# A change to a kernel

A Trainium2 kernel in raw Bass. Each change is traced through the code before it is run; then its result is given, and at the end why.

## The inputs

From the reference program:

~~~python
kernel_name = 'mk_gnn_resnorm_d2_gnn_r64_6af5fe'
~~~

The reference program's inputs, by name, type and shape:

~~~text
x: float32 [512, 128]
src: int32 [16896]
dst: int32 [16896]
edge_type_3: int32 [16896]
edge_weight: float32 [16896]
L0_gnn_conv1_wih: float32 [512, 128]
L0_gnn_conv1_whh: float32 [512, 128]
L0_gnn_conv1_bih: float32 [512]
L0_gnn_conv1_bhh: float32 [512]
L0_gnn_conv1_wl: float32 [128, 128]
L0_gnn_conv1_bl: float32 [128]
L0_gnn_conv1_wr: float32 [128, 128]
L0_gnn_conv2_wih: float32 [512, 128]
L0_gnn_conv2_whh: float32 [512, 128]
L0_gnn_conv2_bih: float32 [512]
L0_gnn_conv2_bhh: float32 [512]
L0_gnn_conv2_wl: float32 [128, 128]
L0_gnn_conv2_bl: float32 [128]
L0_gnn_conv2_wr: float32 [128, 128]
L1_gnn_weight: float32 [3, 128, 128]
~~~

## The kernel

This version passes the check below. Parts that the changes do not touch are left out, as marked.

~~~python
from contextlib import ExitStack
import numpy as np
import concourse.bass as bass
from concourse import mybir
F32 = mybir.dt.float32
F16 = mybir.dt.float16
I32 = mybir.dt.int32
ACT = mybir.ActivationFunctionType
ALU = mybir.AluOpType
P = 128
H_SCALE = 2.0 ** 8
W_SCALE = 2.0 ** 7
G_SCALE = H_SCALE * W_SCALE
X_SCALE = 2.0 ** 4
WX_SCALE = G_SCALE / X_SCALE
EPS = 1e-5
LO = 32
WARM = 9
DIRECT = (1, 2, 12)
HALF = 21
BY_ONEHOT = (0,) + DIRECT + (HALF,)
BUILT = (2, 3, 4, 0, 1)
SPREAD = {1: 3, 2: 4, 4: 0, 5: 1}
GATE_I, GATE_F, GATE_G, GATE_O = range(4)
BANKS = ((GATE_I, GATE_F), (GATE_G, GATE_O))
def build_program(nc, x, src, rel, turned_x, direct_rows, step_columns, src_cols, rel_cols, dst_cols, norm_cols,
                  bias_columns, bias_rows, turned_wih, turned_whh, turned_lin, bl, rgcn_w, out):
    N, C = x.shape
    E = src.shape[0]
    T = E // N
    NR = rgcn_w.shape[0]
    K = N // P
    G = 4 * C
    HN = N // 2
    XS = len(BY_ONEHOT)
    DEEP = 5
    SLOTS = DEEP * K
    fetched = [(l, t) for l in range(2) for t in range(1, T) if t not in DIRECT]
    def gathered_tiles(t):
        return range(K // 2, K) if t == HALF else range(K)
    def picked_half(t, h):
        return t in BY_ONEHOT[:-1] or (t == HALF and h == 0)
    def picked_nodes(e):
        return slice(0, HN if BY_ONEHOT[e] == HALF else N)
    def rows_count(turn, k):
        return sum(k in gathered_tiles(t) for u, (_, t) in enumerate(fetched[:turn + 1]) if u % DEEP == turn % DEEP)
    TILES = E // P
    NM = 12
    GR = NM // 2
    BLOCKS = TILES // NM + 1
    SIZES = (GR,) + (NM,) * (BLOCKS - 2) + (TILES - GR - NM * (BLOCKS - 2),)
    ENDS = ((0, GR),) + ((0, GR, NM),) * (BLOCKS - 2) + ((0, 4, 6),)
    PE_TILES = (6, 5, 4, 5, 4, 5, 4, 5, 4, 5, 5, 4)
    NPE, NG = max(PE_TILES), max(size - by_pe for size, by_pe in zip(SIZES, PE_TILES))
    FIRST = tuple(sum(SIZES[:c]) for c in range(BLOCKS))
    PE_FIRST = tuple(sum(PE_TILES[:c]) for c in range(BLOCKS + 1))
    PT = PE_FIRST[BLOCKS]
    GT = TILES - PT
    PICK_BLOCKS = (0, 5, 9, BLOCKS)
    PICK_PIECES = (3, 4, 1)
    AHEAD = 4
    assert C == P and len(PE_TILES) == BLOCKS and N == G and NM <= SLOTS
    gate_table = [nc.dram_tensor(f"gate_table{l}", (N, G), F32, kind="Internal").ap() for l in range(2)]
    msg_table = nc.dram_tensor("msg_table", (N, NR * C), F32, kind="Internal").ap()
    msg_rows = msg_table.rearrange("n (r c) -> (n r) c", c=C)
    code_table = nc.dram_tensor("code_table", (PT, P), F16, kind="Internal").ap()
    with ExitStack() as ctx:
        early, recurrent_only = ctx.enter_context(ExitStack()), ctx.enter_context(ExitStack())
        def sb_early(name, shape, dt):
            return early.enter_context(nc.sbuf_tensor(name, shape, dt))
        def sb_recurrent(name, shape, dt):
            return recurrent_only.enter_context(nc.sbuf_tensor(name, shape, dt))
        def sb(name, shape, dt):
            return ctx.enter_context(nc.sbuf_tensor(name, shape, dt))
        def sem(name):
            return ctx.enter_context(nc.semaphore(name))
        def pair(name):
            return [sem(f"{name}_{h}") for h in range(2)]
        gates = ctx.enter_context(nc.psum_tensor("gates", [P, 2, 2, 2 * HN], F32))
        work = ctx.enter_context(nc.psum_tensor("work", [P, 4, 512], F32))
# ... lines 81 to 88 left out
        sum_bank = [work[:, b, 0:HN] for b in (3, 2)]
# ... lines 90 to 100 left out
        msg_hi = sb("msg_hi", [P, AHEAD, GR, C], F16)
# ... lines 102 to 117 left out
        msg_lo = sb("msg_lo", [P, AHEAD, GR, C], F16)
# ... lines 119 to 122 left out
        x2 = sb("x2", [P, K, C], F32)
        yT = sb("yT", [P, N], F32)
        aggT = sb("aggT", [P, N], F32)
# ... lines 126 to 146 left out
        ident = sb("ident", [P, P], F32)
# ... lines 148 to 163 left out
        def x_rows(e, k):
            return rows[:, (DEEP - 1) * K + k, e * C:(e + 1) * C]
# ... lines 166 to 170 left out
        mean_var = sb("mean_var", [P, K, 2], F32)
        eps_col = sb("eps_col", [P, 1], F32)
        std = sb("std", [P, K], F32)
        rstd = sb("rstd", [P, K], F32)
# ... lines 175 to 178 left out
        dst_onehot = [rows[:, s // 2, s % 2 * (G // 2):(s % 2 + 1) * (G // 2)].bitcast(F16) for s in range(2 * NM)]
        code = sb("code", [P, PT * P], F16)
        result = sb("result", [P, K, C], F32)
# ... lines 182 to 243 left out
        ln = sem("ln")
        ln_std = sem("ln_std")
# ... lines 246 to 255 left out
        x2_lo_ready = sem("x2_lo_ready")
        rgcn_hi_ready = sem("rgcn_hi_ready")
        rgcn_lo_ready = sem("rgcn_lo_ready")
        scales_ready = sem("scales_ready")
        x2_picked = sem("x2_picked")
        picked_taken = sem("picked_taken")
        multiplied = sem("multiplied")
        first_relation = sem("first_relation")
        second_relation = sem("second_relation")
        relations_added = sem("relations_added")
        edge_rows_in = [[sem(f"edge_rows_in{b}_{n}") for n in range(NG)] for b in range(2)]
        pick_onehot_ready = sem("pick_onehot_ready")
        msg_free = sem("msg_free")
        rows_taken = sem("rows_taken")
        msg_hi_ready = sem("msg_hi_ready")
        msg_lo_ready = sem("msg_lo_ready")
        onehot_ready = sem("onehot_ready")
        aggT_ready = sem("aggT_ready")
        agg_turned = sem("agg_turned")
        result_ready = sem("result_ready")
        result_stored = sem("result_stored")
        def tiles_of(c):
            return [(True, n) for n in range(PE_TILES[c])] + [(False, n) for n in range(SIZES[c] - PE_TILES[c])]
        def pool_first(c):
            return FIRST[c] - PE_FIRST[c]
        def edge_column(c, m):
            by_pe, n = tiles_of(c)[m]
            column = PE_FIRST[c] + n if by_pe else PT + pool_first(c) + n
            return slice(column, column + 1)
        def slot_fills(c, n):
            return sum(SIZES[b] - PE_TILES[b] > n for b in range(c % 2, c + 1, 2))
        def pick_region(c):
            region = sum(c >= b for b in PICK_BLOCKS[1:])
            return region, PE_FIRST[c] - PE_FIRST[PICK_BLOCKS[region]]
        def pick_parts(c):
            half = (PE_TILES[c] + 1) // 2
            return (0, half), (half, PE_TILES[c])
        product_bank = [gate_bank[0], gate_bank[1], work[:, 0, :], work[:, 2, :], work[:, 3, :], gate_bank[2]]
        def product_banks(c):
            return product_bank if c + 1 < BLOCKS else [*product_bank[:3], gate_bank[2]]
        def relation(c, n, r):
            return product_banks(c)[n][:, r * C:(r + 1) * C]
        def groups():
            return [(k, *group) for k, group in enumerate((c, first, end) for c, ends in enumerate(ENDS)
                                                          for first, end in zip(ends, ends[1:]))]
        def apart(t):
            return 3 <= t < T - 1
        def gate_place(t, h, gate):
            if gate == GATE_O and apart(t):
                return o_bank[h]
            b, q = divmod(sum(BANKS, ()).index(gate), 2)
            return gates[:, h, b, q * HN:(q + 1) * HN]
        def steps_apart(l, t):
            return sum(apart(u) for u in range(T)) * l + sum(apart(u) for u in range(t + 1))
        def table_owner(k):
            return 0 if k in (0, 3) else 1
        def pickings(l, e):
            return e - 1 if l == 0 else XS - 2 + e + 1
        def x_part_bank(l, e, part):
            return pick_pair.get((l, e), (work[:, 0, :], work[:, 1, :]))[part]
        def steps_done(l, t):
            return l * T + t + 1
        def store_half(engine, h):
            engine.wait_ge(result_ready, 2 * (h + 1))
            engine.dma_start(out[h * HN:(h + 1) * HN, :].rearrange("(k p) c -> p k c", p=P),
                             result[:, 2 * h:2 * (h + 1), :]).then_inc(result_stored, 16)
        block = ctx.enter_context(nc.Block())
        @block.sync
        def _(sp):
            def store_chunk(l, k):
                sp.wait_ge(table_taken[table_owner(k)], l * (K // 2) + k // 2 + 1)
                sp.dma_start(gate_table[l][k * P:(k + 1) * P, :], table_sb[:, k, :]).then_inc(table_stored, 16)
            sp.dma_start(src_steps[:, 0:2, :], step_columns[:, 0:2, :]).then_inc(src_first_loaded, 16)
            sp.dma_start(bias_in[:, :, :], bias_rows).then_inc(bias_loaded, 16)
            sp.dma_start(src_direct[:, :], direct_rows).then_inc(src_rows_loaded, 16)
            sp.dma_start(bias_in_cols[:, :, :, :], bias_columns).then_inc(cols_loaded, 16)
            sp.dma_start(src_steps[:, 2:, :], step_columns[:, 2:, :]).then_inc(src_loaded, 16)
            sp.wait_ge(x_loaded, 16)
            sp.dma_start(whhT[0][:, :], turned_whh[0]).then_inc(whh_loaded[0], 16)
            for k in range(K):
                store_chunk(0, k)
            sp.dma_start(lin_in[:, :, :], turned_lin).then_inc(lin_loaded, 16)
            sp.dma_start(wihT[1][:, :], turned_wih[1]).then_inc(wih_loaded[1], 16)
            sp.dma_start(whhT[1][:, :], turned_whh[1]).then_inc(whh_loaded[1], 16)
            sp.dma_start(bl1_col[:, :], bl[0].rearrange("(p a) -> p a", a=1)).then_inc(bl_loaded, 16)
            sp.dma_start(bl2_col[:, :], bl[1].rearrange("(p a) -> p a", a=1)).then_inc(bl_loaded, 16)
            sp.dma_start(bl2_rows[:, :], bl[1].partition_broadcast(P)).then_inc(bl_loaded, 16)
            sp.dma_start(rgcn_sb[:, :, :], rgcn_w.rearrange("r i o -> i r o")).then_inc(rgcn_loaded, 16)
            sp.dma_start(src_tiles[:, :], src[0:PT * P].rearrange("(t p) -> t p", p=P)).then_inc(edges_loaded, 16)
            for buf, a in ((rel_picked, rel_cols[:, 0:PT]), (src_edges, src_cols[:, PT:]), (rel_edges, rel_cols[:, PT:]),
                           (dst_edges, dst_cols), (norm_edges, norm_cols)):
                sp.dma_start(buf[:, :], a).then_inc(edges_loaded, 16)
            sp.wait_ge(code_computed, 1)
            sp.dma_start(code_table, code_tiles[:, :]).then_inc(code_stored, 16)
            sp.wait_ge(code_stored, 16)
            for c in range(BLOCKS):
                sp.wait_ge(h_full_ready[0], T // 4 + 2 * c)
                sp.dma_start(code[:, PE_FIRST[c] * P:PE_FIRST[c + 1] * P],
                             code_table[PE_FIRST[c]:PE_FIRST[c + 1], :].rearrange("t p -> (t p)").partition_broadcast(P)
                             ).then_inc(code_loaded, 16)
            for k in range(K):
                store_chunk(1, k)
            for k in range(K):
                sp.wait_ge(msg_taken[k % 2], k // 2 + 1)
                sp.dma_start(msg_table[k * P:(k + 1) * P, :], table2_sb[:, k, :]).then_inc(msg_stored, 16)
            store_half(sp, 0)
            sp.wait_ge(result_stored, 32)
        @block.gpsimd
        def _(pool):
            pool.memset(ident[:, :], 0.0).then_inc(ident_ready, 1)
            pool.wait_ge(ident_ready, 1)
            pool.affine_select(out=ident[:, :], in_=ident[:, :], compare_op=ALU.not_equal, fill=1.0, base=0,
                               pattern=[[-1, P]], channel_multiplier=1).then_inc(ident_ready, 1)
            pool.iota(node_iota_i[:, :], pattern=[[1, N]], base=0, channel_multiplier=0).then_inc(iota_ready, 1)
            pool.iota(block_iota_i[:, :], pattern=[[P, K]], base=0, channel_multiplier=1).then_inc(iota_ready, 1)
            pool.wait_ge(iota_ready, 2)
            pool.tensor_copy(block_iota[:, :], block_iota_i[:, :]).then_inc(iota_ready, 1)
            pool.memset(eps_col[:, :], EPS).then_inc(eps_ready, 1)
            pool.wait_ge(src_first_loaded, 16)
            for e in range(2):
                for k in range(K):
                    pool.indirect_dma_start(
                        x_rows(e, k), None, x,
                        bass.IndirectOffsetOnAxis(src_steps[:, e, k:k + 1], axis=0)
                        ).then_inc(x_rows_in[e][k], 16)
            pool.wait_ge(src_loaded, 16)
            for turn, (l, t) in enumerate(fetched):
                j = turn % DEEP
                if turn == 0 or fetched[turn - 1][0] != l:
                    pool.wait_ge(table_stored, 16 * K * (l + 1))
                if turn == DEEP - 1:
                    pool.wait_ge(rows_turned, 4)
                if turn >= DEEP:
                    pool.wait_ge(gates1[1], steps_done(*fetched[turn - DEEP]))
                for k in gathered_tiles(t):
                    pool.indirect_dma_start(
                        rows[:, j * K + k, :], None, gate_table[l],
                        bass.IndirectOffsetOnAxis(src_steps[:, t, k:k + 1], axis=0)
                        ).then_inc(rows_in[j * K + k], 16)
            pool.wait_ge(edge_ready, 2)
            pool.wait_ge(msg_stored, 16 * K)
            for c in range(BLOCKS):
                for n in range(SIZES[c] - PE_TILES[c]):
                    if c >= 3:
                        pool.wait_ge(rows_taken, pool_first(c - 2) + min(n + 1, SIZES[c - 2] - PE_TILES[c - 2]))
                    pool.indirect_dma_start(
                        edge_rows[:, c % 2, n, :], None, msg_rows,
                        bass.IndirectOffsetOnAxis(msg_index[:, pool_first(c) + n:pool_first(c) + n + 1], axis=0)
                        ).then_inc(edge_rows_in[c % 2][n], 16)
        @block.scalar
        def _(act):
# ... lines 407 to 410 left out
            def high_of_wih(l):
                act.wait_ge(wih_loaded[l], 16)
                act.activation(wih_hi[l][:, :], wihT[l][:, :], ACT.Copy, scale=WX_SCALE).then_inc(wih_hi_ready, 1)
            def high_of_x(half, nodes):
                act.activation(x_hi[:, half, :].rearrange("p k c -> p (k c)"), nodes, ACT.Copy, scale=X_SCALE
                               ).then_inc(x_hi_ready, 1)
            def take_x(l, e):
                act.wait_ge(x_gathered[0], pickings(l, e))
                act.activation(xg_hi[:, e % 2, picked_nodes(e)], x_part_bank(l, e, 0)[:, picked_nodes(e)], ACT.Copy
                               ).then_inc(xg_hi_ready, 1)
            def table_part(l, k):
                act.wait_ge(projected, l * K + k + 1)
                act.activation(table_sb[:, k, :], table_bank[l][k], ACT.Copy, scale=G_SCALE).then_inc(table_taken[0], 1)
            def take_src(e):
                act.wait_ge(src_spread, BUILT.index(e) + 1)
                act.activation(src_direct16[:, e, :], src_bank[e], ACT.Copy).then_inc(src_taken, 1)
            def high_of_rows(e, h):
                act.wait_ge(rows_turned, 2 * e + h + 1)
                act.activation(xg_hi[:, e, h * HN:(h + 1) * HN], row_bank[e][h], ACT.Copy, scale=X_SCALE
                               ).then_inc(rows_hi_ready, 1)
# ... lines 431 to 440 left out
            def tanh_of_cell(h, counted):
                act.wait_ge(c_ready[h], counted)
                act.activation(tanh_c[:, h, :], cell[:, h, :], ACT.Tanh).then_inc(tanh_ready[h], 1)
            def high_of_h(h, counted):
                act.wait_ge(h_full_ready[h], counted)
                act.activation(h_hi[:, h, :], h_full[:, h, :], ACT.Copy).then_inc(h_hi_ready[h], 1)
            def gates_i_f(h, counted):
                act.wait_ge(gates0[h], counted)
                act.activation(act_if[:, h, :], gates[:, h, 0, :], ACT.Sigmoid, scale=1 / G_SCALE).then_inc(if_ready[h], 1)
            def biased_i_f(l, h, counted, wanted):
                act.wait_ge(gates0[h], counted)
                for gate in wanted:
                    ins = act.activation(act_if[:, h, gate * HN:(gate + 1) * HN], gates[:, h, 0, gate * HN:(gate + 1) * HN],
                                         ACT.Sigmoid, scale=1 / G_SCALE, bias=bias_cols[:, l, gate:gate + 1])
                ins.then_inc(if_ready[h], 1)
            def gate_g(h, counted, bias):
                act.wait_ge(gates1[h], counted)
                act.activation(act_g[:, h, :], gates[:, h, 1, 0:HN], ACT.Tanh, scale=1 / G_SCALE, bias=bias
                               ).then_inc(g_ready[h], 1)
            def gate_o(l, t, h, bias):
                if apart(t):
                    act.wait_ge(gates_o[h], steps_apart(l, t))
                act.activation(act_o[:, h, :], gate_place(t, h, GATE_O), ACT.Sigmoid, scale=1 / G_SCALE, bias=bias
                               ).then_inc(o_ready[h], 1)
            act.wait_ge(cols_ready, 1)
            for l in range(2):
# ... lines 467 to 483 left out
                    def i_f(h):
                        if picked_half(t, h):
                            biased_i_f(l, h, now, (GATE_I, GATE_F) if t > 0 else (GATE_I,))
                        else:
                            gates_i_f(h, now)
# ... lines 489 to 510 left out
                def sage_relu(h):
                    act.wait_ge(sage_done, h + 1)
                    act.activation(h1T[:, h * HN:(h + 1) * HN], sage_bank[h], ACT.Relu,
                                   bias=bl1_col[:, :]).then_inc(h1T_ready, 1)
                if l == 0:
                    act.wait_ge(bl_loaded, 48)
# ... lines 517 to 529 left out
            act.activation(yT[:, 0:HN], turned_bank[0], ACT.Copy).then_inc(yT_ready[0], 1)
            def norm_std(counted):
                act.wait_ge(ln, counted)
                act.activation(std[:, :], mean_var[:, :, 1], ACT.Sqrt, bias=eps_col[:, :]).then_inc(ln_std, 1)
            act.wait_ge(eps_ready, 1)
            norm_std(2 * K)
            def take_table(k):
                act.wait_ge(msg_projected, k + 1)
                act.activation(table2_sb[:, k, :], gate_bank[k][:, 0:NR * C], ACT.Copy, scale=rstd[:, k:k + 1]
                               ).then_inc(msg_taken[0], 1)
            def high_of_x2(half):
                act.wait_ge(x2_ready, 2 * half + 2)
                act.activation(x2_hi[:, 2 * half:2 * half + 2, :].rearrange("p k c -> p (k c)"),
                               x2[:, 2 * half:2 * half + 2, :].rearrange("p k c -> p (k c)"), ACT.Copy, scale=X_SCALE
                               ).then_inc(x2_hi_ready, 1)
            act.wait_ge(ln, 2 * K + 1)
            take_table(0)
            high_of_x2(0)
            high_of_x2(1)
            take_table(2)
            def take_picked(c):
                for h, (first, end) in enumerate(pick_parts(c)):
                    banks = work[:, 2 * h:2 * h + 2, :] if c == 0 else gates[:, h, :, :]
                    act.wait_ge(x2_picked, 2 * c + h + 1)
                    act.activation(picked[:, :, first * P:end * P], banks[:, :, 0:(end - first) * P], ACT.Copy
                                   ).then_inc(picked_taken, 1)
            act.wait_ge(scales_ready, NR + 1)
            take_picked(0)
            for k, c, first, end in groups():
                if k >= 2:
                    act.wait_ge(msg_lo_ready, k - 1)
                tiles = tiles_of(c)[first:end]
                for m, (by_pe, n) in enumerate(tiles):
                    if first > 0 and m == GR // 2 and c + 1 < BLOCKS:
                        take_picked(c + 1)
                    if by_pe:
                        act.wait_ge(multiplied, PE_FIRST[c] + n + 1)
                        act.activation(msg_full[:, k % 2, m, :], relation(c, n, 0), ACT.Copy,
                                       scale=pick_scale[:, 0, edge_column(c, first + m)]).then_inc(first_relation, 1)
                    else:
                        act.wait_ge(edge_rows_in[c % 2][n], 16 * slot_fills(c, n))
                        act.activation(msg_full[:, k % 2, m, :], edge_rows[:, c % 2, n, :], ACT.Copy,
                                       scale=norm_edges[:, edge_column(c, first + m)]).then_inc(rows_taken, 1)
                if k >= AHEAD:
                    act.wait_ge(msg_free, k - AHEAD + 1)
                last_by_pe, last = tiles[-1]
                if not last_by_pe:
                    act.wait_ge(rows_taken, pool_first(c) + last + 1)
                if first == 0:
                    act.wait_ge(relations_added, PE_FIRST[c + 1])
                act.activation(msg_hi[:, k % AHEAD, 0:end - first, :], msg_full[:, k % 2, 0:end - first, :], ACT.Copy).then_inc(msg_hi_ready, 1)
                if c == 0:
                    take_picked(1)
            act.wait_ge(msg_free, len(groups()))
            for h in range(2):
                act.activation(aggT[:, h * HN:(h + 1) * HN], work[:, 1, h * HN:(h + 1) * HN], ACT.Relu
                               ).then_inc(aggT_ready, 1)
            norm_std(4 * K + 1)
            store_half(act, 1)
        @block.vector
        def _(dve):
            def high_of_whh(l):
                dve.wait_ge(whh_loaded[l], 16)
                dve.tensor_scalar(whh_hi[l][:, :], whhT[l][:, :], W_SCALE, None,
                                  op0=ALU.mult).then_inc(whh_hi_ready, 1)
            def low_of_wih(l):
                dve.wait_ge(wih_hi_ready, l + 1)
                dve.scalar_tensor_tensor(wih_lo[l][:, :], wihT[l][:, :], WX_SCALE, wih_hi[l][:, :],
                                         op0=ALU.mult, op1=ALU.subtract).then_inc(wih_lo_ready, 1)
            def low_of_x(half, nodes, counted):
                dve.wait_ge(x_hi_ready, counted)
                dve.scalar_tensor_tensor(x_lo[:, half, :].rearrange("p k c -> p (k c)"), nodes, X_SCALE,
                                         x_hi[:, half, :].rearrange("p k c -> p (k c)"),
                                         op0=ALU.mult, op1=ALU.subtract).then_inc(x_lo_ready, 1)
            def low_of_whh(l):
                dve.wait_ge(whh_hi_ready, l + 1)
                dve.scalar_tensor_tensor(whh_lo[l][:, :], whhT[l][:, :], W_SCALE, whh_hi[l][:, :],
                                         op0=ALU.mult, op1=ALU.subtract).then_inc(whh_lo_ready, 1)
            def take_x(l, e):
                dve.wait_ge(x_gathered[1], pickings(l, e))
                dve.tensor_copy(xg_lo[:, e % 2, picked_nodes(e)], x_part_bank(l, e, 1)[:, picked_nodes(e)]
                                ).then_inc(xg_lo_ready, 1)
            def build_onehot(e, blocks=range(K)):
                dve.wait_ge(src_taken, BUILT.index(e) + 1)
                for b in blocks:
                    ins = dve.tensor_scalar(src_onehot[:, e, b, picked_nodes(e)], src_direct16[:, e, picked_nodes(e)],
                                            block_iota[:, b:b + 1], None, op0=ALU.is_equal)
                    if b == K - 1:
                        ins.then_inc(onehot_built, 1)
            def low_of_rows(e, h):
                dve.wait_ge(rows_hi_ready, 2 * e + h + 1)
                dve.scalar_tensor_tensor(xg_lo[:, e, h * HN:(h + 1) * HN], row_bank[e][h], X_SCALE,
                                         xg_hi[:, e, h * HN:(h + 1) * HN], op0=ALU.mult, op1=ALU.subtract
                                         ).then_inc(rows_lo_ready, 1)
            def high_of_bias(l):
                dve.wait_ge(bias_zeroed, 1)
                dve.wait_ge(bias_loaded, 16)
                dve.tensor_copy(bias_parts[0:2, l, :], bias_in[:, l, :]).then_inc(bias_ready, 1)
            def low_of_bias(l):
                dve.wait_ge(bias_ready, 2 * l + 1)
                dve.tensor_tensor(bias_parts[LO:LO + 2, l, :], bias_in[:, l, :], bias_parts[0:2, l, :],
                                  ALU.subtract).then_inc(bias_ready, 1)
# ... lines 632 to 644 left out
            def table_part(l, k):
                dve.wait_ge(projected, l * K + k + 1)
                dve.tensor_scalar(table_sb[:, k, :], table_bank[l][k], G_SCALE, None, op0=ALU.mult).then_inc(table_taken[1], 1)
# ... lines 648 to 659 left out
            def build_pick(region, n):
                piece, b = divmod(n, K)
                base, tiles = PE_FIRST[PICK_BLOCKS[region]], PE_FIRST[PICK_BLOCKS[region + 1]] - PE_FIRST[PICK_BLOCKS[region]]
                first, end = (q * tiles // PICK_PIECES[region] for q in (piece, piece + 1))
                dve.tensor_scalar(pick_onehot[region][:, b, first * P:end * P], code[:, (base + first) * P:(base + end) * P],
                                  block_iota[:, b:b + 1], None, op0=ALU.is_equal).then_inc(pick_onehot_ready, 1)
            def centre_weights():
                dve.wait_ge(mean_ready, 1)
                dve.tensor_tensor(rgcn_centred[:, :], rgcn_sb[:, :, :].rearrange("p r c -> p (r c)"),
                                  work[:, 0, 0:NR * C], ALU.subtract).then_inc(centred_ready, 1)
            def new_h(h, counted):
                dve.wait_ge(tanh_ready[h], counted)
                dve.scalar_tensor_tensor(h_full[:, h, :], act_o[:, h, :], H_SCALE, tanh_c[:, h, :],
                                         op0=ALU.mult, op1=ALU.mult).then_inc(h_full_ready[h], 1)
            def high_of_h(h, counted):
                dve.wait_ge(tanh_ready[h], counted)
                dve.scalar_tensor_tensor(h_hi[:, h, :], act_o[:, h, :], H_SCALE, tanh_c[:, h, :],
                                         op0=ALU.mult, op1=ALU.mult).then_inc(h_hi_ready[h], 1)
            def low_of_h(h, counted):
                dve.wait_ge(h_hi_ready[h], counted)
                if h == 1:
                    dve.wait_ge(h_full_ready[h], counted + (counted - 1) // (T - 1))
                dve.tensor_tensor(h_lo[:, h, :], h_full[:, h, :], h_hi[:, h, :], ALU.subtract
                                  ).then_inc(h_lo_ready[h], 1)
            def first_cell(h):
                dve.wait_ge(g_ready[h], l * T + 1)
                dve.tensor_tensor(cell[:, h, :], act_if[:, h, 0:HN], act_g[:, h, :], ALU.mult).then_inc(c_ready[h], 1)
            def build_picks(blocks):
                if l == 1:
                    for b in blocks:
                        build_pick(0, b)
            def products(h, now):
                dve.wait_ge(if_ready[h], now)
                dve.tensor_tensor(prod_fc[:, h, :], act_if[:, h, HN:], cell[:, h, :], ALU.mult)
                dve.wait_ge(g_ready[h], now)
                dve.tensor_tensor(prod_ig[:, h, :], act_if[:, h, 0:HN], act_g[:, h, :], ALU.mult
                                  ).then_inc(ig_ready[h], 1)
            def new_cell(h, step):
                dve.wait_ge(ig_ready[h], step)
                dve.tensor_tensor(cell[:, h, :], prod_ig[:, h, :], prod_fc[:, h, :], ALU.add
                                  ).then_inc(c_ready[h], 1)
            def before_steps(l):
                if l == 1:
                    centre_weights()
                    for h in range(2):
                        low_of_x(slice(2 * h, 2 * h + 2), x_bank[h], 2 + h)
                    dve.wait_ge(table_stored, 16 * K)
                    table_part(1, 1)
                    table_part(1, 2)
                    take_x(1, 0)
                    take_x(1, 1)
                    dve.wait_ge(code_loaded, 16 * BLOCKS)
            def beside_first_layer(t):
                if t == 4:
# ... lines 714 to 753 left out
            for l in range(2):
# ... lines 755 to 766 left out
                for t in range(1, T):
# ... lines 768 to 794 left out
                    new_h(1, now)
            steps = [0]
            def link(ins):
                steps[0] += 1
                ins.then_inc(ln, 1)
            def count_stats(chunks):
                for k in chunks:
                    link(dve.bn_stats(stats[:, k, :], summed(k)))
            def aggregate(chunks, counted):
                for n, k in enumerate(chunks):
                    dve.wait_ge(ln, counted + n + 1)
                    link(dve.bn_aggr(mean_var[:, k, :], stats[:, k, :]))
            def deviation(which):
                dve.wait_ge(ln_std, which + 1)
                link(dve.reciprocal(rstd[:, :], std[:, :]))
                dve.wait_ge(ln, steps[0])
            def summed(k):
                return sum_bank[k // 2][:, k % 2 * P:(k % 2 + 1) * P]
            def normalise(dest, ready):
                for k in range(K):
                    dve.tensor_scalar(dest[:, k, :], summed(k), mean_var[:, k, 0:1], rstd[:, k:k + 1],
                                      op0=ALU.subtract, op1=ALU.mult).then_inc(ready, 1)
            for h in range(2):
                dve.wait_ge(sage_done, 3 + h)
                count_stats((2 * h, 2 * h + 1))
            aggregate(range(K), 0)
            dve.wait_ge(turned_sum_done, 2)
            dve.tensor_tensor(yT[:, HN:], turned_bank[1], xT_biased[:, HN:], ALU.add).then_inc(yT_ready[1], 1)
            deviation(0)
            normalise(x2, x2_ready)
            def take_table(k):
                dve.wait_ge(msg_projected, k + 1)
                dve.tensor_scalar(table2_sb[:, k, :], gate_bank[k][:, 0:NR * C], rstd[:, k:k + 1], None,
                                  op0=ALU.mult).then_inc(msg_taken[1], 1)
            take_table(1)
            for half in range(2):
                dve.wait_ge(x2_ready, 2 * half + 2)
                dve.wait_ge(x2_hi_ready, half + 1)
                dve.scalar_tensor_tensor(x2_lo[:, 2 * half:2 * half + 2, :].rearrange("p k c -> p (k c)"),
                                         x2[:, 2 * half:2 * half + 2, :].rearrange("p k c -> p (k c)"), X_SCALE,
                                         x2_hi[:, 2 * half:2 * half + 2, :].rearrange("p k c -> p (k c)"),
                                         op0=ALU.mult, op1=ALU.subtract).then_inc(x2_lo_ready, 1)
            take_table(3)
            def build_dst(k, c, first, end, wanted=slice(None)):
                if k >= AHEAD:
                    dve.wait_ge(msg_free, k - AHEAD + 1)
                for m in range(first, end)[wanted]:
                    dve.tensor_scalar(dst_onehot[k % AHEAD * GR + m - first], node_iota[:, :], dst_f[:, edge_column(c, m)], None,
                                      op0=ALU.is_equal).then_inc(onehot_ready, 1)
            def add_relation(c, k, n, r):
                counted = PE_FIRST[c] + n + 1
                if r == 1:
                    dve.wait_ge(first_relation, counted)
                else:
                    dve.wait_ge(second_relation, counted)
                dve.scalar_tensor_tensor(msg_full[:, k % 2, n, :], relation(c, n, r), pick_scale[:, r, edge_column(c, n)],
                                         msg_full[:, k % 2, n, :], op0=ALU.mult, op1=ALU.add
                                         ).then_inc((second_relation, relations_added)[r - 1], 1)
            def relations_of(c):
                return ([(0, 1)] + [add for n in range(1, PE_TILES[c]) for add in ((n, 1), (n - 1, 2))]
                        + [(PE_TILES[c] - 1, 2)])
            def low_of_messages(k, first_tile, end_tile):
                return dve.tensor_tensor(msg_lo[:, k % AHEAD, first_tile:end_tile, :],
                                         msg_full[:, k % 2, first_tile:end_tile, :],
                                         msg_hi[:, k % AHEAD, first_tile:end_tile, :], ALU.subtract)
            def tiles_in(k):
                return groups()[k][3] - groups()[k][2] if k < len(groups()) else 0
            build_dst(*groups()[0])
            build_dst(*groups()[1], slice(0, GR // 2))
            for k, c, first, end in groups():
                if first == 0:
# ... lines 866 to 873 left out
                    if c == 1:
                        build_dst(*groups()[k + 1])
                elif c == 1:
                    build_dst(*groups()[k + 1])
                if 4 <= k < 4 + K:
                    build_pick(2, k - 4)
                dve.wait_ge(msg_hi_ready, k + 1)
                if first == 0 and c > 1 and k + 2 < len(groups()):
                    build_next = groups()[k + 2]
                    low_of_messages(k, 0, 2)
                    build_dst(*build_next, slice(0, 2))
                    low_of_messages(k, 2, 4)
                    build_dst(*build_next, slice(2, 3))
                    low_of_messages(k, 4, end - first).then_inc(msg_lo_ready, 1)
                    build_dst(*build_next, slice(3, None))
                else:
                    low_of_messages(k, 0, end - first).then_inc(msg_lo_ready, 1)
            for h in range(2):
                dve.wait_ge(agg_turned, h + 1)
                counted = steps[0]
                count_stats((2 * h, 2 * h + 1))
                aggregate((2 * h, 2 * h + 1), counted)
            deviation(1)
            normalise(result, result_ready)
        @block.tensor
        def _(pe):
            def add_bias(l, k, first=False, last=False):
                return pe.matmul(table_bank[l][k], ones16[:, :], bias_parts[:, l, :], start=first, stop=last,
                                 skip_group_check=True)
            def project(l, inT, k, first=False, last=False):
                return pe.matmul(table_bank[l][k], inT[:, k * P:(k + 1) * P], wihT[l][:, :], start=first, stop=last,
                                 skip_group_check=True)
            def keep_warm(bank, n):
                for _ in range(n):
                    pe.matmul(bank, zeros16[:, 0:P], zeros16[:, :], start=True, stop=True)
            pe.wait_ge(warm_ready, 1)
            keep_warm(work[:, 0, :], WARM)
            def gather_x(l, e):
                pe.wait_ge(onehot_built, BUILT.index(e) + 1)
                for part, x_part in enumerate((x_hi, x_lo)):
                    for k in range(K):
                        pe.wait_ge((x_hi_ready, x_lo_ready)[part], 1 if l == 0 else 2 + k // 2)
                        mm = pe.matmul(x_part_bank(l, e, part)[:, picked_nodes(e)], x_part[:, k, :], src_onehot[:, e, k, picked_nodes(e)], start=(k == 0),
                                       stop=(k == K - 1), skip_group_check=True)
                    mm.then_inc(x_gathered[part], 1)
            def opens_bank(t, gate):
                return gate in (GATE_I, GATE_G) or (gate == GATE_O and apart(t))
            def gathered_part(l, t, h, wanted, last=False):
                e = BY_ONEHOT.index(t)
                for gate in wanted:
                    for n, (w, x_part) in enumerate(((wih_hi, xg_hi), (wih_lo, xg_hi), (wih_hi, xg_lo))):
                        mm = pe.matmul(gate_place(t, h, gate), w[l][:, gate * P:(gate + 1) * P],
                                       x_part[:, e % 2, h * HN:(h + 1) * HN], start=(opens_bank(t, gate) and n == 0),
                                       stop=(last and gate == wanted[-1] and n == 2), skip_group_check=True)
                return mm
            def gathered_taken(l, e):
                pe.wait_ge(xg_hi_ready, pickings(l, e))
                pe.wait_ge(xg_lo_ready, pickings(l, e))
            def turn_rows(e, h):
                for k in (2 * h, 2 * h + 1):
                    pe.wait_ge(x_rows_in[e][k], 16)
                    mm = pe.transpose(row_bank[e][h][:, (k - 2 * h) * P:(k - 2 * h + 1) * P], x_rows(e, k), ident[:, :])
                mm.then_inc(rows_turned, 1)
            def first_gates(l):
                for h in range(2):
# ... lines 939 to 951 left out
            def spread_src(e):
                pe.matmul(src_bank[e], row_pick[:, e:e + 1].to_broadcast([P, P]), src_rows16[:, :], start=True, stop=True
                          ).then_inc(src_spread, 1)
# ... lines 955 to 958 left out
            pe.wait_ge(bias_ready, 2)
            add_bias(0, 0, last=True).then_inc(projected, 1)
            add_bias(0, 1, last=True).then_inc(projected, 1)
            pe.wait_ge(src_rows_ready, 1)
            spread_src(2)
            project(0, xT, 2, first=True)
            add_bias(0, 2, last=True).then_inc(projected, 1)
            pe.wait_ge(ident_ready, 2)
            turn_rows(0, 0)
            project(0, xT, 3, first=True)
            add_bias(0, 3, last=True).then_inc(projected, 1)
            turn_rows(0, 1)
            pe.wait_ge(wih_hi_ready, 1)
# ... lines 972 to 978 left out
            for l in range(2):
                hi, lo = whh_hi[l], whh_lo[l]
                def input_part(t, h, wanted):
                    for gate in wanted:
                        for k in range(2):
                            pe.matmul(gate_place(t, h, gate)[:, k * P:(k + 1) * P],
                                      rows[:, j * K + 2 * h + k, gate * P:(gate + 1) * P], ident[:, :], is_transpose=True,
                                      start=(opens_bank(t, gate) and k == 0), stop=False, skip_group_check=True)
                def products(t, h, wanted, weights, state, last=False):
                    for gate in wanted:
                        for w in weights:
                            mm = pe.matmul(gate_place(t, h, gate), w[:, gate * P:(gate + 1) * P],
                                           state[:, h, :], start=False, stop=last and gate == wanted[-1],
                                           skip_group_check=True)
                    return mm
# ... lines 994 to 1006 left out
                def picked_input(t, h):
                    before, e = l * T + t, BY_ONEHOT.index(t)
                    if l == 0 and t == 1:
                        pe.wait_ge(rows_lo_ready, 2 + h + 1)
                    else:
                        gathered_taken(l, e)
                    pe.wait_ge(if_ready[h], before)
                    gathered_part(l, t, h, BANKS[0])
                    pe.wait_ge(g_ready[h], before)
                    pe.wait_ge(o_ready[h], before)
                    gathered_part(l, t, h, BANKS[1])
# ... lines 1018 to 1058 left out
                def linear_turned(h):
                    pe.matmul(turned_bank[h], linT[:, 3, :], h1T[:, h * HN:(h + 1) * HN], start=(h == 1), stop=False,
                              skip_group_check=True)
                def sage_node_major(h):
                    pe.wait_ge(h_full_ready[h], T * (l + 1))
                    for k in range(2):
                        mm = pe.matmul(sum_bank[h][:, k * P:(k + 1) * P], h_full[:, h, k * P:(k + 1) * P],
                                       linT[:, 2, :], start=False, stop=(k == 1), skip_group_check=True)
                    mm.then_inc(sage_done, 1)
                def sage_turned_sum(h):
                    pe.matmul(turned_bank[h], linT[:, 2, :], h_full[:, h, :], start=False, stop=True,
                              skip_group_check=True).then_inc(turned_sum_done, 1)
                def sage_turned(h):
                    pe.wait_ge(h_full_ready[h], T * (l + 1))
                    pe.matmul(sage_bank[h], linT[:, 0, :], h_full[:, h, :], start=False, stop=True,
                              skip_group_check=True).then_inc(sage_done, 1)
                if l == 0:
                    pe.wait_ge(whh_hi_ready, 2)
# ... lines 1077 to 1095 left out
                    def turn_x(h):
                        for n in range(2):
                            k = 2 * h + n
                            mm = pe.transpose(x_bank[h][:, n * P:(n + 1) * P], h1T[:, k * P:(k + 1) * P], ident[:, :])
                        mm.then_inc(x_turned, 1)
                    sage_turned(1)
                    pe.wait_ge(h1T_ready, 1)
                    turn_x(0)
                    project(1, h1T, 0, last=True).then_inc(projected, 1)
                    pe.wait_ge(h1T_ready, 2)
                    turn_x(1)
                    project(1, h1T, 1, last=True).then_inc(projected, 1)
                    add_bias(1, 3, first=True)
                    project(1, h1T, 2, last=True).then_inc(projected, 1)
                    project(1, h1T, 3, last=True).then_inc(projected, 1)
                    pe.wait_ge(centred_ready, 1)
                    gather_x(1, 0)
# ... lines 1113 to 1129 left out
            for k in range(K):
                pe.wait_ge(yT_ready[k // 2], 1)
                pe.matmul(gate_bank[k][:, 0:NR * C], yT[:, k * P:(k + 1) * P], rgcn_centred[:, :], start=True, stop=True
                          ).then_inc(msg_projected, 1)
            def pick_bank(c, h, part):
                return work[:, 2 * h + part, :] if c == 0 else gates[:, h, part, :]
            def pick(c):
                region, skipped = pick_region(c)
                pe.wait_ge(pick_onehot_ready, K * sum(PICK_PIECES[:region + 1]))
                if c >= 1:
                    pe.wait_ge(relations_added, PE_FIRST[c - 1] + 2)
                for h, ends in enumerate(pick_parts(c)):
                    if h == 1 and c >= 1 and PE_TILES[c - 1] == len(product_bank):
                        pe.wait_ge(relations_added, PE_FIRST[c])
                    first, end = ((skipped + n) * P for n in ends)
                    if c == 1 and h == 1:
                        for odd in range(2):
                            pe.wait_ge(msg_taken[odd], K // 2)
                    for part, x2_part in enumerate((x2_hi, x2_lo)):
                        for k in range(K):
                            if c == 0 and h == 0:
                                pe.wait_ge((x2_hi_ready, x2_lo_ready)[part], 1 + k // 2)
                            mm = pe.matmul(pick_bank(c, h, part)[:, 0:end - first], x2_part[:, k, :], pick_onehot[region][:, k, first:end],
                                           start=(k == 0), stop=(k == K - 1))
                    mm.then_inc(x2_picked, 1)
            table_in_bank = {0: 0, 1: 1, 5: 2}
            def multiply(c):
                for n in range(PE_TILES[c]):
                    if n in (0, pick_parts(c)[1][0]):
                        pe.wait_ge(picked_taken, 2 * c + (1 if n == 0 else 2))
                    if n == 0 and c >= 1:
                        pe.wait_ge(relations_added, PE_FIRST[c])
                    if c == 0 and n in table_in_bank:
                        pe.wait_ge(msg_taken[table_in_bank[n] % 2], table_in_bank[n] // 2 + 1)
                    for i, (part, w) in enumerate(((0, rgcn_hi), (0, rgcn_lo), (1, rgcn_hi))):
                        mm = pe.matmul(product_banks(c)[n][:, 0:NR * C], picked[:, part, n * P:(n + 1) * P], w[:, :],
                                       start=(i == 0), stop=(i == 2))
                    mm.then_inc(multiplied, 1)
            def add_residual():
                pe.wait_ge(relations_added, PE_FIRST[BLOCKS - 1])
                for n in range(K):
                    pe.matmul(sum_bank[n // 2][:, n % 2 * P:(n % 2 + 1) * P], ident[:, :], x2[:, n, :], start=(n % 2 == 0),
                              stop=False, skip_group_check=True)
            def add_messages(k, count, part):
                for m in range(count):
                    mm = pe.matmul(work[:, 1, :], part[:, k % AHEAD, m, :], dst_onehot[k % AHEAD * GR + m], start=False, stop=False,
                                   skip_group_check=True)
                return mm
            pick(0)
            pe.wait_ge(rgcn_lo_ready, 1)
            multiply(0)
            pe.matmul(work[:, 1, :], zeros16[:, 0:P], zeros16[:, :], start=True, stop=False, skip_group_check=True)
            for k, c, first, end in groups():
                if c + 1 < BLOCKS:
                    if first == 0:
                        pick(c + 1)
                    else:
                        multiply(c + 1)
                        if c + 2 == BLOCKS:
                            add_residual()
                pe.wait_ge(onehot_ready, FIRST[c] + end)
                pe.wait_ge(msg_hi_ready, k + 1)
                add_messages(k, end - first, msg_hi)
                pe.wait_ge(msg_lo_ready, k + 1)
                add_messages(k, end - first, msg_lo).then_inc(msg_free, 1)
                if c == 0:
                    multiply(1)
            for h in range(2):
                pe.wait_ge(aggT_ready, h + 1)
                for k in range(2):
                    mm = pe.matmul(sum_bank[h][:, k * P:(k + 1) * P], aggT[:, h * HN + k * P:h * HN + (k + 1) * P],
                                   ident[:, :], start=False, stop=(k == 1), skip_group_check=True)
                mm.then_inc(agg_turned, 1)
_LSTM = ["wih", "whh", "bih", "bhh", "wl", "bl", "wr"]
_INS = (["x", "src", "dst", "edge_type_3", "edge_weight"]
        + [f"L0_gnn_conv{l}_{w}" for l in (1, 2) for w in _LSTM] + ["L1_gnn_weight"])
def lay_out(arrays):
    n, c = arrays["in_x"].shape
    laid = {"turned_x": arrays["in_x"].T}
    for l in range(2):
        for w in ("wih", "whh"):
            laid[f"turned_{w}{l}"] = arrays[f"in_L0_gnn_conv{l + 1}_{w}"].T
    laid["turned_lin"] = np.stack([arrays[f"in_L0_gnn_conv{l}_{w}"].T for l in (1, 2) for w in ("wl", "wr")], axis=1)
    steps = arrays["in_src"].reshape(n, -1)
    laid["direct_rows"] = steps.T[list(BY_ONEHOT)]
    laid["step_columns"] = steps.reshape(n // P, P, -1).transpose(1, 2, 0)
    biases = [[arrays[f"in_L0_gnn_conv{l}_{w}"].reshape(4, P) for w in ("bih", "bhh")] for l in (1, 2)]
    laid["bias_columns"] = np.array(biases).transpose(3, 0, 1, 2)
    laid["bias_rows"] = np.array(biases).reshape(2, 2, -1).transpose(1, 0, 2)
    for name, a in (("src", "src"), ("rel", "edge_type_3"), ("dst", "dst"), ("norm", "edge_weight")):
        laid[f"{name}_cols"] = arrays[f"in_{a}"].reshape(-1, P).T
    return {name: np.ascontiguousarray(a) for name, a in laid.items()}
def kernel(**inputs):
# ... lines 1223 to 1226 left out
    for name in _INS:
        a = np.ascontiguousarray(inputs[name])
        arrays[f"in_{name}"] = a
        aps[name] = nc.dram_tensor(f"in_{name}", a.shape, mybir.dt.from_np(a.dtype), kind="ExternalInput").ap()
    out = nc.dram_tensor("out", inputs["x"].shape, F32, kind="ExternalOutput").ap()
    laid = lay_out(arrays)
    for name, a in laid.items():
        arrays[name] = a
        aps[name] = nc.dram_tensor(name, a.shape, mybir.dt.from_np(a.dtype), kind="ExternalInput").ap()
# ... lines 1236 to 1244 left out
~~~

## The check

Each version is built for the chip and then run in the instruction-level simulator with its race detector on. The run must end, and the outputs must be finite and agree with the reference within bounds. A version can fail by a data race, a semaphore race, a deadlock, NaN or inf, wrong values, a read of memory that it has not written, or a refusal by the build. The simulator fills memory that was never written with NaN and refuses most reads of bytes that still belong to an earlier tile. The race detector takes semaphore waits and drains, with what follows from them, as order. Queue order serves between TensorE's matmuls and transposes, except in the row-tile case below; on another engine it does not order a compute instruction's write after an earlier compute instruction's read, whatever the distance. It also counts as data races, when nothing orders them, two engines on one PSUM bank and 32-partition quadrant, reads included; two matmuls from different row tiles of one tiling mode into one bank and quadrant; and two Pool instructions in which different Q7 cores both read or both write the same 16 partitions, the cores being counted from each operand's start partition. A wait on an engine's compute instruction covers its earlier compute instructions. Most reads of SBUF or PSUM bytes last written under another tensor's name are refused, padding included.

## Change 1, to the kernel above

~~~diff
--- before.py
+++ after.py
@@ -271,6 +271,7 @@
         msg_lo_ready = sem("msg_lo_ready")
         onehot_ready = sem("onehot_ready")
         aggT_ready = sem("aggT_ready")
+        half_summed = sem("half_summed")
         agg_turned = sem("agg_turned")
         result_ready = sem("result_ready")
         result_stored = sem("result_stored")
@@ -580,11 +581,14 @@
                 act.activation(msg_hi[:, k % AHEAD, 0:end - first, :], msg_full[:, k % 2, 0:end - first, :], ACT.Copy).then_inc(msg_hi_ready, 1)
                 if c == 0:
                     take_picked(1)
-            act.wait_ge(msg_free, len(groups()))
             for h in range(2):
+                act.wait_ge(half_summed, h + 1)
                 act.activation(aggT[:, h * HN:(h + 1) * HN], work[:, 1, h * HN:(h + 1) * HN], ACT.Relu
                                ).then_inc(aggT_ready, 1)
-            norm_std(4 * K + 1)
+            for h in range(2):
+                act.wait_ge(ln, 2 * K + 1 + 4 * (h + 1))
+                act.activation(std[:, 2 * h:2 * h + 2], mean_var[:, 2 * h:2 * h + 2, 1], ACT.Sqrt, bias=eps_col[:, :]
+                               ).then_inc(ln_std, 1)
             store_half(act, 1)
         @block.vector
         def _(dve):
@@ -810,8 +814,8 @@
                 dve.wait_ge(ln, steps[0])
             def summed(k):
                 return sum_bank[k // 2][:, k % 2 * P:(k % 2 + 1) * P]
-            def normalise(dest, ready):
-                for k in range(K):
+            def normalise(dest, ready, chunks=range(K)):
+                for k in chunks:
                     dve.tensor_scalar(dest[:, k, :], summed(k), mean_var[:, k, 0:1], rstd[:, k:k + 1],
                                       op0=ALU.subtract, op1=ALU.mult).then_inc(ready, 1)
             for h in range(2):
@@ -893,8 +897,11 @@
                 counted = steps[0]
                 count_stats((2 * h, 2 * h + 1))
                 aggregate((2 * h, 2 * h + 1), counted)
-            deviation(1)
-            normalise(result, result_ready)
+            for h in range(2):
+                dve.wait_ge(ln_std, 2 + h)
+                link(dve.reciprocal(rstd[:, 2 * h:2 * h + 2], std[:, 2 * h:2 * h + 2]))
+                dve.wait_ge(ln, steps[0])
+                normalise(result, result_ready, range(2 * h, 2 * h + 2))
         @block.tensor
         def _(pe):
             def add_bias(l, k, first=False, last=False):
@@ -1165,28 +1172,32 @@
                         mm = pe.matmul(product_banks(c)[n][:, 0:NR * C], picked[:, part, n * P:(n + 1) * P], w[:, :],
                                        start=(i == 0), stop=(i == 2))
                     mm.then_inc(multiplied, 1)
-            def add_residual():
+            def add_residual(h):
                 pe.wait_ge(relations_added, PE_FIRST[BLOCKS - 1])
-                for n in range(K):
-                    pe.matmul(sum_bank[n // 2][:, n % 2 * P:(n % 2 + 1) * P], ident[:, :], x2[:, n, :], start=(n % 2 == 0),
+                for k in range(2):
+                    pe.matmul(sum_bank[h][:, k * P:(k + 1) * P], ident[:, :], x2[:, 2 * h + k, :], start=(k == 0),
                               stop=False, skip_group_check=True)
-            def add_messages(k, count, part):
+            def add_messages(k, count, part, nodes=slice(0, N)):
                 for m in range(count):
-                    mm = pe.matmul(work[:, 1, :], part[:, k % AHEAD, m, :], dst_onehot[k % AHEAD * GR + m], start=False, stop=False,
-                                   skip_group_check=True)
+                    mm = pe.matmul(work[:, 1, nodes], part[:, k % AHEAD, m, :], dst_onehot[k % AHEAD * GR + m][:, nodes],
+                                   start=False, stop=False, skip_group_check=True)
                 return mm
+            def turn_sums(h):
+                pe.wait_ge(aggT_ready, h + 1)
+                for k in range(2):
+                    mm = pe.matmul(sum_bank[h][:, k * P:(k + 1) * P], aggT[:, h * HN + k * P:h * HN + (k + 1) * P],
+                                   ident[:, :], start=False, stop=(k == 1), skip_group_check=True)
+                mm.then_inc(agg_turned, 1)
             pick(0)
             pe.wait_ge(rgcn_lo_ready, 1)
             multiply(0)
             pe.matmul(work[:, 1, :], zeros16[:, 0:P], zeros16[:, :], start=True, stop=False, skip_group_check=True)
-            for k, c, first, end in groups():
+            for k, c, first, end in groups()[:-2]:
                 if c + 1 < BLOCKS:
                     if first == 0:
                         pick(c + 1)
                     else:
                         multiply(c + 1)
-                        if c + 2 == BLOCKS:
-                            add_residual()
                 pe.wait_ge(onehot_ready, FIRST[c] + end)
                 pe.wait_ge(msg_hi_ready, k + 1)
                 add_messages(k, end - first, msg_hi)
@@ -1194,12 +1205,21 @@
                 add_messages(k, end - first, msg_lo).then_inc(msg_free, 1)
                 if c == 0:
                     multiply(1)
-            for h in range(2):
-                pe.wait_ge(aggT_ready, h + 1)
-                for k in range(2):
-                    mm = pe.matmul(sum_bank[h][:, k * P:(k + 1) * P], aggT[:, h * HN + k * P:h * HN + (k + 1) * P],
-                                   ident[:, :], start=False, stop=(k == 1), skip_group_check=True)
-                mm.then_inc(agg_turned, 1)
+            def add_both_parts(k, c, first, end, nodes):
+                pe.wait_ge(onehot_ready, FIRST[c] + end)
+                pe.wait_ge(msg_hi_ready, k + 1)
+                add_messages(k, end - first, msg_hi, nodes)
+                pe.wait_ge(msg_lo_ready, k + 1)
+                return add_messages(k, end - first, msg_lo, nodes)
+            before_last, last = groups()[-2:]
+            add_both_parts(*before_last, slice(0, HN))
+            add_both_parts(*before_last, slice(HN, N))
+            add_both_parts(*last, slice(0, HN)).then_inc(half_summed, 1)
+            add_both_parts(*last, slice(HN, N)).then_inc(half_summed, 1)
+            add_residual(0)
+            turn_sums(0)
+            add_residual(1)
+            turn_sums(1)
 _LSTM = ["wih", "whh", "bih", "bhh", "wl", "bl", "wr"]
 _INS = (["x", "src", "dst", "edge_type_3", "edge_weight"]
         + [f"L0_gnn_conv{l}_{w}" for l in (1, 2) for w in _LSTM] + ["L1_gnn_weight"])
~~~

### Trace

1. The hunks in order.
   - A new semaphore `half_summed`.
   - ACT: `act.wait_ge(msg_free, len(groups()))` goes. Each half waits on `half_summed` at h + 1 and then reads `work[:, 1, h * HN:(h + 1) * HN]` into `aggT`. The final `norm_std` becomes two half-width Sqrt instructions, waiting on `ln` and incrementing `ln_std`.
   - DVE: `normalise` takes `chunks`. The tail does a reciprocal and a normalise per half (`rstd`, `std`, `result`, `ln`, `ln_std`, `result_ready`).
   - PE: `add_residual(h)` per half (`sum_bank[h]`), `add_messages` with a `nodes` column slice, and a new `turn_sums(h)`.
   - PE loop: stops at `groups()[:-2]`. The residual call leaves the loop, and the last two groups are added by column half with increments of `half_summed`, then residual and turn for each half.

2. Geometry. N == G = 4 * 128 = 512 and HN = 256. `work` is `[P, 4, 512]` F32, so `work[:, 1, :]` is 512 * 4 = 2048 bytes per partition, which is one whole PSUM bank. `sum_bank` is bank 3 of `work` for h = 0 and bank 2 for h = 1. BLOCKS = 12, so the groups number 1 + 2 * 10 + 2 = 23, k = 0..22. The last two are block 11 with ends (0, 4) and (4, 6), so 4 tiles and 2 tiles.

3. Does the shortened loop drop work? `groups()[:-2]` covers k = 0..20, ending with (20, 10, 6, 12). At that trip c + 1 = 11 < 12 and first = 6, so `multiply(11)` still runs. At k = 19, `pick(11)` runs. For k = 21 and 22, c + 1 < BLOCKS is false, so neither call is lost. Nothing is dropped.

4. Does `msg_free` still reach every wait? The loop now gives 21 increments. The waits left are `k - AHEAD + 1` on ACT and in `build_dst`, at most 22 - 4 + 1 = 19. The only wait for 23 was the removed ACT line. This closes without a deadlock.

5. `ln` and `ln_std`. Before the tail, `ln` has 4 stats, 4 aggregates and 1 reciprocal, so 9. Half 0 adds 2 + 2, giving 13; half 1 gives 17. ACT waits for 2K + 1 + 4(h + 1) = 13 and 17, which match. `ln_std` is 1 from `norm_std(2 * K)`, then 2 and 3; DVE waits for 2 + h = 2 and 3. The reciprocals bring `ln` to 18 and 19, and DVE waits for `steps[0]` each time. Only DVE increments `ln` and only ACT increments `ln_std`, so no wait can be met by a stranger's increment.

6. `std` and `rstd` reuse. ACT's write of `std[:, 0:2]` follows the first reciprocal, because `ln` 13 covers step 9. DVE's write of `rstd[:, 0:2]` follows earlier DVE reads, since ACT's Sqrt waited on later DVE instructions and DVE waits on that Sqrt. ACT's own reads of `rstd` in `take_table` precede the Sqrt, so the wait on `ln_std` covers them. `mean_var[:, 2h:2h+2]` is disjoint by half, so half 1's aggregation cannot touch what half 0's Sqrt reads. `result_ready` counts 2 then 4, which is what `store_half` expects.

7. Is the moved residual legal? `add_residual(h)` starts with `start=(k == 0)` on bank 3 or 2. Products use those banks only through `product_bank[3]` and `[4]` in blocks before the last; block 11 uses `product_bank[:3]` and `gate_bank[2]`. The wait `relations_added >= PE_FIRST[11]` puts the readers of block 10 first. The first residual matmul clears that bank's bits, its second k overwrites clear columns, and `turn_sums(h)` then adds with `start=False`. The values are right. PE writing bank 2 in half 1 while DVE takes statistics from bank 3 touches different banks, and DVE reads bank 2 only after `agg_turned` 2.

8. Sliced matmuls. `dst_onehot[...]` is 256 F32 columns bitcast to 512 F16, so `[:, 0:256]` and `[:, 256:512]` are in bounds and match a 256-column output. The zeroing matmul with `start=True` set the bits over the used bank earlier, and every message matmul still uses `start=False`, so each column gets the same sums.

9. The early read of bank 1. PE issues
   `add_both_parts(*last, slice(0, HN)).then_inc(half_summed, 1)`
   and directly after it
   `add_both_parts(*last, slice(HN, N)).then_inc(half_summed, 1)`.
   Question: does anything hold the second call until ACT has read the first half? Its waits are `onehot_ready` at FIRST[11] + 6, `msg_hi_ready` at 23 and `msg_lo_ready` at 23. All three are the same values that the first call already waited for, so they pass at once. None of them concerns `aggT_ready`; the first wait on that is in `turn_sums(0)`, after the second call and `add_residual(0)`.

10. ACT's side. After writing `msg_hi` for k = 22, ACT goes to `act.wait_ge(half_summed, 1)`. It is met when the last low-part matmul of columns 0..255 completes. ACT then reads `work[:, 1, 0:256]` on all 128 partitions. In the same span PE runs 2 high and 2 low matmuls into `work[:, 1, 256:512]`, also on all 128 partitions. The bytes are disjoint, yet both lie in one 2 KiB bank and in all four quadrants.

11. Does disjoint addressing save it? The Trainium skill's PSUM page says a TensorE write and a ScalarE read on the same bank and 32-partition quadrant at once collide, even at disjoint columns, and asks for semaphores by bank and quadrant rather than by address. The check also names such pairs as data races, reads included. The removed wait for `msg_free` at 23 was what kept ACT off the bank until all PE writes were finished. The order is missing on every schedule: PE's second call has no dependence on ACT's first read, and that read depends on only the first increment.

12. The other half: ACT's read of columns 256..511 waits for `half_summed` 2, after which PE writes no more to bank 1. That one closes, as does `aggT` for the turns through `aggT_ready`.

13. Weighing. Counts, values and capacity hold, and no wait is left unmet. The single fault is in steps 9 to 11: ACT reads half 0 of PSUM bank 1 of `work` while PE's matmuls for half 1 write the same bank and quadrants, with nothing between them. The forecast is that the race detector reports a PSUM bank conflict between ScalarE and TensorE.

Verdict before the run: it fails with a data race (chance of passing: 3 in 100).

### Result

The version failed with a data race.

~~~text
PsumBankConflict: PSUM bank conflict (core 0): Activation READ(work) and the earlier PE WRITE(work) both use PSUM bank 5, partitions 0-31, and nothing orders them: the earlier instruction is PE instruction #3421 and engine Activation is only synchronized with PE instructions through #3417.
Prior Instruction I-9699 :  PE Matmult out=[dt.float32@work_set+768:[[2048, 128], [1, 256]]] in=[dt.float16@rows_set+6912:[[20480, 128], [1, 256]], dt.float16@msg_lo_set+1664:[[3072, 128], [1, 128]]] start_tensor_calc=False stop_tensor_calc=False tile_size=(128, 128) tile_position=(0, 0)  update:S[half_summed]++1
Current Instruction I-2879 : ACT Activation wait:S[half_summed]>=1 out=[dt.float32@aggT_set:[[512, 128], [1, 256]]] in=[dt.float32@work_set+512:[[2048, 128], [1, 256]], 0, 1, 0] func=ActivationFunctionType.Relu  update:S[aggT_ready]++1
~~~

## Trying a fix

Steps 9 to 11 found it. PE #3421, writing work_set+768, is the second `*last` call's final low-part matmul, four past #3417; ACT reads work_set+512 after `half_summed` 1. PSUM bank 5 is bank 1 of `work`. A repair can hold that call until `aggT_ready` 1.

~~~diff
--- before.py
+++ after.py
@@ -1216,4 +1216,5 @@
             add_both_parts(*before_last, slice(HN, N))
             add_both_parts(*last, slice(0, HN)).then_inc(half_summed, 1)
+            pe.wait_ge(aggT_ready, 1)
             add_both_parts(*last, slice(HN, N)).then_inc(half_summed, 1)
             add_residual(0)
~~~

ACT increments `aggT_ready` when its first Relu has read bank 1, so the wait orders PE's remaining writes after that read; `half_summed` 2 orders the second read after them. No cycle arises: the first Relu needs only the first increment, which PE issues before the wait. Per-half residuals, turns and normalising remain. The risk left is a hidden fault in the statistics tail, whose counts and banks recount correctly. Chance of passing: 93 in 100.

The patched version passed the check.

The run confirms that one wait clears the conflict and that no second fault was hidden behind it; the patched version was not run on a chip. The patch cures the fault. It gives up the overlap of the last group's second-half matmuls with ACT's first Relu. `add_residual(0)`, which writes another bank, could stand before the wait; that order was not run.

## Why change 1 failed

The deciding rule, in the Trainium skill's PSUM page, goes by bank and 32-partition quadrant, not by address. Before the change, ACT's wait for the last `msg_free` put both reads after every write to that bank. A chip is exposed too: that page measures a collision error and wrong data when such accesses overlap, even at disjoint columns. Whether they would overlap in time here was not run.

The trace in hindsight. Steps 9 to 11 decided it, and they hold: order between the two engines was missing, and disjoint bytes did not replace it.

The patched version keeps the split Sqrt, reciprocal and normalise of steps 5 and 6, the residual placement of step 7 and the column slices of step 8. All of them went through the check together in a passing run, so the counts and sums argued there are borne out in the simulator.

To carry over. When a change lets ScalarE or VectorE read one column half of a PSUM bank early, check that no access by another engine to that bank in the same quadrants, such as a later TensorE write to the other half, is left unordered with the read; disjoint columns do not separate them.
